# A change to a kernel

A Trainium2 kernel in raw Bass. Each change is traced through the code before it is run; then its result is given, and at the end why.

## The inputs

From the reference program:

~~~python
kernel_name = 'mk_gnn_preln_d4_gnn_r16_031f81'
~~~

The reference program's inputs, by name, type and shape:

~~~text
x: float32 [6250, 128]
src: int32 [100000]
dst: int32 [100000]
edge_attr_128: float32 [100000, 128]
L0_gnn_w1: float32 [128, 128]
L0_gnn_b1: float32 [128]
L0_gnn_w2: float32 [128, 128]
L0_gnn_b2: float32 [128]
L1_gnn_Wq: float32 [128, 128]
L1_gnn_bq: float32 [128]
L1_gnn_Wk: float32 [128, 128]
L1_gnn_bk: float32 [128]
L1_gnn_Wv: float32 [128, 128]
L1_gnn_bv: float32 [128]
L1_gnn_We: float32 [128, 128]
L1_gnn_Wskip: float32 [128, 128]
L1_gnn_bskip: float32 [128]
L1_gnn_Wbeta: float32 [384, 1]
L1_gnn_ln_gamma: float32 [128]
L1_gnn_ln_beta: float32 [128]
L2_gnn_W_neigh1: float32 [128, 128]
L2_gnn_b_neigh1: float32 [128]
L2_gnn_W_self1: float32 [128, 128]
L2_gnn_b_self1: float32 [128]
L2_gnn_W_neigh2: float32 [128, 128]
L2_gnn_b_neigh2: float32 [128]
L2_gnn_W_self2: float32 [128, 128]
L2_gnn_b_self2: float32 [128]
L3_gnn_W_src: float32 [128, 128]
L3_gnn_b_src: float32 [128]
L3_gnn_W_dst: float32 [128, 128]
L3_gnn_b_dst: float32 [128]
L3_gnn_W_edge: float32 [256, 128]
L3_gnn_b_edge: float32 [128]
L3_gnn_W_gate: float32 [384, 3]
L3_gnn_b_gate: float32 [3]
~~~

## The kernel

This version passes the check below. Parts that the changes do not touch are left out, as marked.

~~~python
import numpy as np
import concourse.bass as bass
from concourse import mybir
from contextlib import ExitStack, contextmanager
P = 128
NODES, EDGES, D = 6250, 100000, 128
HEADS = 8
HEAD_DIM = D // HEADS
BLOCKS = -(-NODES // P)
TAIL = NODES - (BLOCKS - 1) * P
TILES = -(-EDGES // P)
STEPS_MAX = TILES + BLOCKS - 1
# ... lines 13 to 18 left out
PAIRS = -(-TILES // 2)
# ... lines 20 to 25 left out
VBLOCKS = -(-(NODES + PAIRS + 1) // P)
VSTEPS = VBLOCKS + BLOCKS - 1
# ... lines 28 to 45 left out
GROUP = 7
GROUPS = BLOCKS // GROUP
# ... lines 48 to 64 left out
EPS = 1e-5
# ... lines 66 to 76 left out
BIASES = """L0_b2 L1_bq L1_bk L1_bv L1_bskip L1_gamma L1_beta L1_Wbeta_out L1_Wbeta_skip
# ... lines 78 to 96 left out
def pair_loop(engine, count, step):
    with engine.Fori(0, count // 2) as i:
        for s in range(2):
            step(i * 2 + s, s)
    for n in range(count // 2 * 2, count):
        step(n, n % 2)
class Chain:
    def __init__(self, engine, sem):
        self.engine, self.sem, self.count, self.turn = engine, sem, 0, None
    def after(self, instruction):
        instruction.then_inc(self.sem, 1)
        self.count += 1
        self.engine.wait_ge(self.sem, self.count if self.turn is None else self.turn + self.count)
# ... lines 110 to 118 left out
def program(nc, a, out):
    F32, I32, BF16 = mybir.dt.float32, mybir.dt.int32, mybir.dt.bfloat16
    ALU, ACT, AX = mybir.AluOpType, mybir.ActivationFunctionType, mybir.AxisListType
    PE, DVE, SP, ACTIVATION = (mybir.EngineType.PE, mybir.EngineType.DVE, mybir.EngineType.SP,
                               mybir.EngineType.Activation)
    ds = bass.ds
    with ExitStack() as ctx:
# ... lines 126 to 154 left out
        acc_flat = sb("acc", [P, BLOCKS * ATT_W])
        def by_block(flat, n=BLOCKS, width=D):
            return flat[:, 0:n * width].rearrange("p (b f) -> p b f", f=width)
        x, h, t, w, acc = (by_block(v) for v in (x_flat, h_flat, t_flat, w_flat, acc_flat))
        stat = sb("stat", [P, 8, BLOCKS])
        dinv, half_dinv, half_dinv2, inv_deg, root_deg = (
            sb(n, [P, BLOCKS]) for n in ("dinv", "half_dinv", "half_dinv2", "inv_deg", "root_deg"))
        logits_flat = sb("logits", [P, 2 * BLOCKS * 4])
# ... lines 163 to 189 left out
        w_logit = sb("w_logit", [P, 8])
# ... lines 191 to 222 left out
        halves = part(attr_t_flat, 0, (BLOCKS, 6))
# ... lines 224 to 243 left out
        before = sb("before", [P, CHUNKS], I32)
# ... lines 245 to 308 left out
        def sem(name):
            if name not in sems:
                sems[name] = ctx.enter_context(nc.semaphore(name))
            return sems[name]
# ... lines 313 to 322 left out
        def weight(name):
            return weights_once[:, WEIGHTS_ONCE.index(name), :] if name in WEIGHTS_ONCE else weights[:, WEIGHTS.index(name), :]
# ... lines 325 to 423 left out
        def pairs_dve(dve, chain):
# ... lines 425 to 452 left out
            nc.vector.tensor_tensor(v_begun, v_tops.unsqueeze(1).broadcast_to((P, PAIR_CHUNKS, VBLOCKS)),
                                    pair_small[:, 5, :].unsqueeze(2).broadcast_to((P, PAIR_CHUNKS, VBLOCKS)), ALU.is_ge).then_inc(sem("asked"), 1)
# ... lines 455 to 595 left out
        def v_steps_dve(dve, chain):
# ... lines 597 to 607 left out
            nc.vector.scalar_tensor_tensor(col(V_COUNT), col(V_LAST), 1.0, col(V_FIRST), ALU.add, ALU.subtract).then_inc(sem("asked"), 1)
            dve.wait_ge(sem("answered"), ANSWERED.index("v_summed") + 1)
            chain.after(nc.vector.tensor_tensor(col(V_START), banks(4)[:, 2 * BLOCKS:2 * BLOCKS + 1], col(V_COUNT), ALU.subtract))
            nc.vector.tensor_tensor(col(V_LEAD), col(V_FIRST), col(V_START), ALU.subtract).then_inc(sem("asked"), 1)
# ... lines 612 to 665 left out
        def split_act(act, j, source):
            def high(g):
                act.wait_ge(sem("source_ready"), j * GROUPS + g + 1)
                nc.scalar.activation(group(xs, g)[:, :, 0:D], group(source, g), ACT.Copy).then_inc(sem("high_ready"), 1)
            def middle(g):
                act.wait_ge(sem("left_ready"), j * GROUPS + g + 1)
                nc.scalar.activation(group(xs, g)[:, :, D:2 * D], group(left_over, g), ACT.Copy).then_inc(sem("middle_ready"), 1)
# ... lines 673 to 677 left out
        def split_dve(dve, j, source, make):
            def left(g):
                dve.wait_ge(sem("high_ready"), j * GROUPS + g + 1)
                nc.vector.tensor_tensor(group(left_over, g), group(source, g), group(xs, g)[:, :, 0:D], ALU.subtract).then_inc(sem("left_ready"), 1)
            def low(g):
                dve.wait_ge(sem("middle_ready"), j * GROUPS + g + 1)
                dve.wait_ge(sem("left_ready"), j * GROUPS + g + 1)
                nc.vector.tensor_tensor(group(xs, g)[:, :, 2 * D:SPLIT], group(left_over, g), group(xs, g)[:, :, D:2 * D],
                                        ALU.subtract).then_inc(sem("xs_ready"), 1)
# ... lines 687 to 693 left out
        def dense_pe(pe, j):
            def multiply(v, s, turn, first=False):
                wait(pe, sem("y_ready"), j * VBLOCKS + v - 1)
                at = banks(s)[:, 0:SPLIT]
                for hf in range(2):
                    pe.wait_ge(adj_in[2 * s + hf], 16 * (turn + j * (VBLOCKS // 2) + 1))
# ... lines 700 to 705 left out
            def combine(s, n, block):
                pe.wait_ge(sem("hot_v_ready"), j * VSTEPS + s + 1)
                if not isinstance(s, int) or s >= STEP_RING:
                    pe.wait_ge(sem("sum_added"), s + (j * VSTEPS - STEP_RING + 1))
                nc.tensor.matmul(combined(n), hot_v[:, n % STEP_RING, :], one(y, block), start=True, stop=True).then_inc(sem("summed"), 1)
            def combine_pair(v, first, n, blocks):
                pe.wait_ge(sem("y_ready"), v + j * VBLOCKS)
                for e in range(PAIR_STEPS):
                    combine(first + e, n + e, blocks[e])
            blocks = registers(PE, v_row, 0, PAIR_STEPS * (PEELED - LATER_V), VBLOCKS - 1)
# ... lines 716 to 719 left out
            with pe.Fori(PEELED // 2, VBLOCKS // 2) as i:
                blocks = registers(PE, v_row, i * 4 - 2 * LATER_V, 2 * PAIR_STEPS, VBLOCKS - 1)
                for s in range(2):
                    multiply(i * 2 + s, s, i)
# ... lines 724 to 738 stand in the diff
                dve.wait_ge(sem("y_high"), j * VBLOCKS + v + 1)
                dve.sem_inc(sem("turn"), 1)
                nc.vector.tensor_tensor(one(y, v), one(y, v), banks(s)[:, D:2 * D], ALU.add).then_inc(sem("y_middle"), 1)
                dve.wait_ge(sem("y_middle"), j * VBLOCKS + v + 1)
                dve.sem_inc(sem("turn"), 1)
                nc.vector.tensor_tensor(one(y, v), one(y, v), banks(s)[:, 2 * D:SPLIT], ALU.add).then_inc(sem("y_ready"), 1)
            def make_hots(first, n):
                for e in range(PAIR_STEPS):
                    nc.vector.tensor_tensor(hot_v[:, (n + e) % STEP_RING, :], iota[:], rel_v[:, ds(first + e, 1)].broadcast_to((P, P)),
                                            ALU.is_equal).then_inc(sem("hot_v_ready"), 1)
            def add_pair(first, n, blocks):
                for e in range(PAIR_STEPS):
                    dve.wait_ge(sem("summed"), j * VSTEPS + first + (e + 1))
                    wait(dve, sem("sum_added"), j * VSTEPS + first + e)
                    nc.vector.tensor_tensor(one(acc, blocks[e]), one(acc, blocks[e]), combined(n + e), ALU.add).then_inc(sem("sum_added"), 1)
            for v in range(LATER_V):
                take(v, v % 2)
            make_hots(0, 0)
            blocks = registers(DVE, b_row, 0, PAIR_STEPS, BLOCKS - 1)
            take(LATER_V, LATER_V % 2)
            make_hots(PAIR_STEPS, PAIR_STEPS)
            add_pair(0, 0, blocks)
            def turn(i, behind=lambda v: None):
                blocks = registers(DVE, b_row, i * 4 - 2 * LATER_V, 2 * PAIR_STEPS, BLOCKS - 1)
                for s in range(2):
                    take(i * 2 + s, s)
                    add_pair(i * 4 + (2 * s - 2 * LATER_V), 2 * s - 2 * LATER_V, blocks[2 * s:])
                    make_hots(i * 4 + (2 * s - 2 * LATER_V + PAIR_STEPS), 2 * s - 2 * LATER_V + PAIR_STEPS)
                    behind(i * 2 + s)
            def complete_at(v):
                dve.wait_ge(sem("sum_added"), j * VSTEPS + 2 * (v - LATER_V) + PAIR_STEPS)
                complete(v - EARLY_FROM)
            turns = (VBLOCKS if complete is None else EARLY_FROM) // 2
            with dve.Fori((LATER_V + 1) // 2, turns) as i:
                turn(i)
            for i in range(turns, VBLOCKS // 2):
                turn(i, complete_at)
            blocks = registers(DVE, b_row, VSTEPS - PAIR_STEPS, PAIR_STEPS, BLOCKS - 1)
            add_pair(VSTEPS - PAIR_STEPS, VSTEPS - PAIR_STEPS, blocks)
            dve.wait_ge(sem("sum_added"), (j + 1) * VSTEPS)
        def group(v, g):
            return v[:, ds(g * GROUP, GROUP), :]
        def group_nodes(v, g):
            return v[:, ds(g * GROUP, GROUP)].unsqueeze(2).broadcast_to((P, GROUP, D))
        LEFT_RING = 3
        left_ring = [part(work, (2 + k) * GROUP * D, (GROUP, D)) for k in range(LEFT_RING)]
        def split_products_act(act, j, products, ahead=lambda g: None):
            def high(g):
                nc.scalar.activation(group(xs, g)[:, :, 0:D], products.output(act, g, 0), ACT.Copy).then_inc(sem("high_ready"), 1)
            def middle(g):
                act.wait_ge(sem("left_ready"), j * GROUPS + g + 1)
                nc.scalar.activation(group(xs, g)[:, :, D:2 * D], left_ring[g % LEFT_RING], ACT.Copy).then_inc(sem("middle_ready"), 1)
# ... lines 791 to 802 left out
        def split_products_dve(dve, j, products):
            def left(g):
                dve.wait_ge(sem("high_ready"), j * GROUPS + g + 1)
                nc.vector.tensor_tensor(left_ring[g % LEFT_RING], products.output(dve, g, 0), group(xs, g)[:, :, 0:D],
                                        ALU.subtract).then_inc(sem("left_ready"), 1)
                dve.wait_ge(sem("left_ready"), j * GROUPS + g + 1)
                dve.sem_inc(sem("g_used"), 1)
            def low(g):
                dve.wait_ge(sem("middle_ready"), j * GROUPS + g + 1)
                nc.vector.tensor_tensor(group(xs, g)[:, :, 2 * D:SPLIT], left_ring[g % LEFT_RING], group(xs, g)[:, :, D:2 * D],
                                        ALU.subtract).then_inc(sem("xs_ready"), 1)
            for g in range(GROUPS):
                left(g)
                products.outputs[1][2](g, products.output(dve, g, 1)).then_inc(sem("g_used"), 1)
# ... lines 817 to 819 left out
        class Products:
# ... lines 821 to 830 left out
            def copy(self, act, g):
                act.wait_ge(sem("g_t"), self.src0 + g + 1)
                nc.scalar.activation(self.turned(g), banks(0, 2)[:, 0:GROUP * P].rearrange("p (b f) -> p b f", f=P),
                                     self.function).then_inc(sem("g_t_copied"), 1)
            def act(self, act, ahead=lambda g: None):
                ahead(0)
                ahead(1)
                for g in range(GROUPS):
                    self.copy(act, g)
                    if g + 2 < GROUPS:
                        ahead(g + 2)
            def pe(self, pe, sums=0):
                def turn(g):
                    pe.wait_ge(sem(self.event), g + 1)
                    wait(pe, sem("g_t_copied"), self.src0 + g)
                    for j in range(GROUP):
                        last = nc.tensor.transpose(banks(0, 2)[:, j * P:(j + 1) * P], self.source[:, g * GROUP + j, :], ident[:])
                    last.then_inc(sem("g_t"), 1)
                def multiply(g):
                    pe.wait_ge(sem("g_t_copied"), self.src0 + (g + 1 if self.event is not None else 0))
                    for o, (matrix, columns, _) in enumerate(self.outputs):
                        wait(pe, sem("g_used"), self.out0 + max(self.number(g, o) - OUT_SETS + 1, 0))
                        pe.sem_inc(sem("turn"), 1)
                        for j in range(GROUP):
                            last = nc.tensor.matmul(self.place(g, o)[:, j, 0:columns], self.turned(g)[:, j, :], matrix, start=True, stop=True)
                        last.then_inc(sem("g_out"), 1)
                if self.event is None:
                    for g in range(GROUPS):
                        multiply(g)
                    return
                turn(0)
                for g in range(GROUPS):
                    if g + 1 < GROUPS:
                        turn(g + 1)
                    if g == 0:
                        wait(pe, sem("sum_added"), sums)
                    multiply(g)
# ... lines 868 to 873 left out
                    take(g, self.output(dve, g, o)).then_inc(sem("g_used"), 1)
# ... lines 875 to 879 left out
        def with_bias(target, name):
            return lambda g, src: nc.vector.tensor_tensor(group(target, g), src, bias(name, GROUP), ALU.add)
        def onto(target):
            return lambda g, src: nc.vector.tensor_tensor(group(target, g), group(target, g), src, ALU.add)
        def onto_scaled(target, source, by, g):
            for j in range(GROUP):
                b = g * GROUP + j
# ... lines 887 to 893 stand in the diff
            wide = b_logit[:].unsqueeze(1).broadcast_to((P, GROUP, 8))
            nc.vector.tensor_tensor(group(logits_src, g), src[:, :, 0:4], wide[:, :, 0:4], ALU.add)
            return nc.vector.tensor_tensor(group(logits_dst, g), src[:, :, 4:8], wide[:, :, 4:8], ALU.add)
        def take_skip(g, src):
            return nc.vector.tensor_scalar(stat[:, 6, ds(g * GROUP, GROUP)], src[:, :, 0], b_skip_beta[:], None, ALU.add)
        p_l0 = Products("l0_ready", acc, [(weight("L0_w1"), D, take_l0)], ACT.Relu)
        p_qkv = Products("qkv_ready", h, [(weight("L1_Wk"), D, with_bias(acc, "L1_bk")), (weight("L1_Wv"), D, with_bias(w, "L1_bv"))],
                         turned=lambda g: group(t, g))
        p_q = Products(None, h, [(weight("L1_Wskip"), D, with_bias(h, "L1_bskip")), (w_skip_beta[:], 1, take_skip),
# ... lines 903 to 923 stand in the diff
                b = g * GROUP + j
# ... lines 925 to 941 stand in the diff
                    b = g * GROUP + j
                    last = nc.scalar.activation(target[:, ds(b, 1), :].rearrange("p b f -> p (b f)"),
                                                source[:, ds(b, 1), :].rearrange("p b f -> p (b f)"), function,
# ... lines 945 to 952 stand in the diff
        ATT_TURN0 = TURN0[ATT_PASS]
        RING2 = 2
        def part_weights(k, i, r):
# ... lines 956 to 961 left out
        UNROLLED = STRETCH_PARTS[0] // PARTS
        STORE_BACK, LOAD_BACK, WEIGHT_BACK, WEIGH_BACK, HOT_BACK, SUM_BACK, ADD_BACK = 3, 29, 30, 31, 31, 32, 33
# ... lines 964 to 984 left out
        def part_of(k, i, r, back):
            at = FIRST_PART[k] + r - back
            n = i * PARTS + at
            if isinstance(n, int):
                of = stretch_of(max(n, 0))
            else:
                of = k if back < UNROLLED * PARTS else k - 1
# ... lines 992 to 1026 left out
        def att_sp(sp, k):
            def step(i, r):
# ... lines 1029 to 1034 left out
                m, of, turn, rm = part_of(k, i, r, LOAD_BACK)
# ... lines 1036 to 1079 left out
        def weighed(engine, of, turn, r):
            engine.wait_ge(sem("exp_ready"), FIRST_PIECE[of + 1])
            engine.wait_ge(value_in[r], 32 * (turn + FIRST_PART[of] // PARTS + 1))
# ... lines 1083 to 1088 left out
        def att_pool(pool):
            pool.wait_ge(sem("table_out"), KV_TABLE)
            pool.wait_ge(sem("g_out"), p_qkv.out0 + p_qkv.number(GROUPS, 0))
# ... lines 1092 to 1100 left out
        def weights_act(act, m, of, turn, r):
            wait(act, sem("win_done"), (m - PARTS + 1) * U)
            act.sem_inc(sem("turn"), 1)
            act.wait_ge(sem("exp_ready"), FIRST_PIECE[of + 1])
            nc.scalar.activation(msg_att[:, r * U:(r + 1) * U, D:ATT_W], part_weights(of, turn, r), ACT.Copy).then_inc(sem("msg_weights"), 1)
        def hot_act(act, m, r):
# ... lines 1107 to 1109 left out
            nc.scalar.activation(hot_sum[:, r * U:(r + 1) * U, :], banks(1), ACT.Relu, bias=1.0, scale=-1.0).then_inc(sem("hot_by_act"), 1)
# ... lines 1111 to 1115 left out
        def att_act(act, k):
            def copy(n, r):
# ... lines 1118 to 1121 left out
                nc.scalar.activation(hot_t[:, r % RING2], banks(1), ACT.Relu, bias=1.0, scale=-1.0).then_inc(sem("att_copied"), 1)
            def step(i, r):
# ... lines 1124 to 1131 left out
                m, of, turn, rm = part_of(k, i, r, WEIGHT_BACK)
# ... lines 1133 to 1156 left out
        def job_act(act, k, name, g):
            piece = slice(g * U * P, (g + 1) * U * P)
            target, source = {
# ... lines 1160 to 1170 left out
            nc.scalar.activation(target, source, ACT.Copy).then_inc(sem("job_copied"), 1)
# ... lines 1172 to 1176 left out
        def tail_act(act):
            act.wait_ge(sem("exp_ready"), FIRST_PIECE[STRETCHES])
            for m in range(TAIL_PART, ALL_PARTS):
# ... lines 1180 to 1184 left out
                nc.scalar.activation(tail_hot(m).rearrange("p u n -> p (u n)"), banks(6 + m % TAIL_HOTS), ACT.Relu, bias=1.0, scale=-1.0).then_inc(sem("hot_by_act"), 1)
        def att_pe(pe, k):
# ... lines 1187 to 1230 left out
            def step(i, r):
                p = i * PARTS + r if k and isinstance(i, int) else None
                n, of, local, _ = part_of(k, i, r, 0)
# ... lines 1234 to 1243 left out
                m, of, local, rm = part_of(k, i, r, HOT_BACK)
# ... lines 1245 to 1285 left out
        def att_dve(dve, chain, k):
# ... lines 1287 to 1320 left out
            def step(i, r, pair=0, half=0):
                n, of, turn, rn = part_of(k, i, r, 2)
# ... lines 1323 to 1325 left out
                m, of, turn, rm = part_of(k, i, r, WEIGH_BACK)
# ... lines 1327 to 1456 left out
        def take_max(dve, chain, k):
            for g in range(RUN_PARTS[k]):
                dve.wait_ge(sem("job_copied"), job_number(k, "back", g) + 1)
                piece = slice(g * U * P, (g + 1) * U * P)
                nc.vector.tensor_tensor(scores[k % 2][:, piece], scores[k % 2][:, piece], resets_all[:, piece], ALU.subtract).then_inc(sem("turn_used"), 1)
# ... lines 1462 to 1470 left out
        def beta_act(act):
            act.wait_ge(sem("beta_dve"), 1)
            nc.scalar.activation(stat[:, 1, :], stat[:, 0, :], ACT.Exp, scale=-1.0).then_inc(sem("beta_exp"), 1)
        def att_end_dve(dve, chain):
            sums = by_block(acc_flat, BLOCKS, ATT_W)
            rz = part(edge_flat, 0, (BLOCKS, HEADS))
            def by_head(v, g):
                return group(v, g)[:, :, 0:D].rearrange("p b (h d) -> p b h d", h=HEADS)
            def normalise(g):
                nc.vector.tensor_tensor(by_head(w, g), by_head(sums, g), group(rz, g).unsqueeze(3).broadcast_to((P, GROUP, HEADS, HEAD_DIM)),
                                        ALU.mult).then_inc(sem("att_out"), 1)
            def weigh_out(g):
                dve.wait_ge(sem("att_out"), g + 1)
                nc.vector.tensor_tensor(group(h, g), group(w, g), bias("L1_Wbeta_out", GROUP), ALU.mult).then_inc(sem("out_weighed"), 1)
            def sum_out(g):
                dve.wait_ge(sem("out_weighed"), g + 1)
                nc.vector.tensor_reduce(stat[:, 0, ds(g * GROUP, GROUP)], group(h, g), AX.X, ALU.add).then_inc(sem("beta_out"), 1)
            chain.after(nc.vector.tensor_scalar(rz, sums[:, :, D:ATT_W], 0.5, None, ALU.max))
            chain.after(nc.vector.reciprocal(rz, rz))
# ... lines 1490 to 1497 left out
            nc.vector.tensor_tensor(stat[:, 0, :], stat[:, 0, :], stat[:, 6, :], ALU.add).then_inc(sem("beta_dve"), 1)
            dve.wait_ge(sem("h_moved"), 32)
            for g in range(GROUPS):
                nc.vector.tensor_tensor(group(t, g), group(t, g), group(w, g), ALU.subtract).then_inc(sem("mix_out"), 1)
            dve.wait_ge(sem("beta_exp"), 1)
            chain.after(nc.vector.tensor_scalar(stat[:, 1, :], stat[:, 1, :], 1.0, None, ALU.add))
            chain.after(nc.vector.reciprocal(stat[:, 2, :], stat[:, 1, :]))
            dve.sem_inc(sem("beta_dve"), 1)
            with chain.loop(GROUPS, 1) as g:
                dve.wait_ge(sem("mix_scaled"), g + 1)
# ... lines 1508 to 1514 stand in the diff
            def shift_rows(g):
                dve.wait_ge(sem("att_weighted"), g + 1)
                nc.vector.tensor_tensor(group(w, g), group(w, g), bias("L1_beta", GROUP), ALU.add).then_inc(sem("att_affine"), 1)
            def onto_x(g):
                dve.wait_ge(sem("att_affine"), g + 1)
                nc.vector.scalar_tensor_tensor(group(x, g), group(w, g), 0.0, group(x, g), ALU.max, ALU.add).then_inc(sem("x_mixed"), 1)
# ... lines 1521 to 1531 left out
        def scale_nodes(act, g, target, factor, event):
            for j in range(GROUP):
                b = g * GROUP + j
                at = target[:, ds(b, 1), :].rearrange("p b f -> p (b f)")
                last = nc.scalar.activation(at, at, ACT.Copy, scale=factor(b))
            last.then_inc(sem(event), 1)
        def mix_act(act):
            act.wait_ge(sem("beta_dve"), 2)
            with act.Fori(0, GROUPS) as g:
                act.wait_ge(sem("mix_out"), g + 1)
                act.sem_inc(sem("turn"), 1)
                scale_nodes(act, g, t, lambda b: stat[:, 2, ds(b, 1)], "mix_scaled")
# ... lines 1544 to 1548 left out
        def gate_pool(pool):
            for g in (GROUPS - 2, GROUPS - 1):
                pool.wait_ge(*gate_stored(g))
            pool.wait_ge(sem("g_out"), p_gate.out0 + p_gate.number(GROUPS, 0))
# ... lines 1553 to 1559 left out
        def gate_act(act):
# ... lines 1561 to 1563 left out
            def copy(i, r):
# ... lines 1565 to 1567 left out
                nc.scalar.activation(hot_t[:, r % RING2], banks(0), ACT.Relu, bias=1.0, scale=-1.0).then_inc(sem("gate_copied"), 1)
                if not isinstance(i, int) or i:
                    act.wait_ge(sem("win_done"), gate_sums.done0 + U * ((i - 1) * PARTS + r + 1))
                nc.scalar.activation(hot[:, r * U:(r + 1) * U, :], banks(1), ACT.Relu, bias=1.0, scale=-1.0).then_inc(sem("gate_copied"), 1)
# ... lines 1572 to 1606 left out
        def gate_dve(dve, chain):
            def logits(i, r):
# ... lines 1609 to 1616 left out
                nc.vector.tensor_tensor(z, z, gate_max[r % RING2].unsqueeze(2).broadcast_to((P, U, 4)),
                                        ALU.subtract).then_inc(sem("gate_in"), 1)
            def gates(i, r):
# ... lines 1620 to 1623 left out
                nc.vector.reciprocal(gate_max[r % RING2], gate_sum[r % RING2]).then_inc(sem("gate_step"), 1)
# ... lines 1625 to 1643 left out
            with dve.Fori(0, GROUPS) as g:
                nc.vector.tensor_tensor(group(sums, g), group(sums, g), group(sums2, g), ALU.add).then_inc(sem("gates_summed"), 1)
            with chain.loop(GROUPS, 1) as g:
# ... lines 1647 to 1652 left out
                nc.vector.tensor_tensor(group(x, g), at, group(w, g), ALU.add).then_inc(sem("out_ready"), 1)
# ... lines 1654 to 1659 left out
        def gate_end_pool(pool):
            sums = by_block(acc_flat, BLOCKS, GATE_W)
            with pool.Fori(0, GROUPS) as g:
# ... lines 1663 to 1668 left out
                pool.tensor_tensor(group(w, g), group(w, g), group(x, g), ALU.add).then_inc(sem("gate2_part"), 1)
# ... lines 1670 to 1685 left out
        def derived_dve(dve, chain):
# ... lines 1687 to 1690 left out
            def add(into, other, op=ALU.add):
                target = biases[:, BIASES.index(into), :]
# ... lines 1693 to 1711 left out
        def _(sp):
# ... lines 1713 to 1757 left out
            for g in range(GROUPS):
                sp.wait_ge(sem("g_used"), p_qkv.out0 + p_qkv.number(g, 1) + 1)
                for k, source in enumerate((acc, w)):
                    sp.dma_start(blocks_of(node_rows(tab_kv)[:, :, k * D:(k + 1) * D], g), blocks_of(source, g)).then_inc(sem("table_out"), 16)
            sp.wait_ge(sem("window_in"), 16 * 2)
            att_sp_begin(sp)
            sp.wait_ge(sem("g_used"), p_q.out0 + p_q.number(GROUPS, 0))
# ... lines 1765 to 1770 left out
            with nc.allow_non_contiguous_dma(reason="four logits of each node"):
                for g in range(GROUPS):
                    sp.wait_ge(sem("g_used"), p_gate.out0 + p_gate.number(g, 2) + 1)
                    for columns, source in ((slice(0, D), acc), (slice(D, KV), h), (slice(KV, GATE_ROW), logits_src)):
                        sp.dma_start(blocks_of(node_rows(tab_gate)[:, :, columns], g), blocks_of(source, g)).then_inc(gate_stored(g)[0], 16)
# ... lines 1776 to 1821 left out
            gate_pool(pool)
            gate_end_pool(pool)
        @block.scalar
# ... lines 1825 to 1831 stand in the diff
            dense_act(act, 0)
# ... lines 1833 to 1857 stand in the diff
        def _(pe):
            pe.wait_ge(sem("tiles_compared"), 1)
            for c in range(TILE_CHUNKS):
# ... lines 1861 to 1876 left out
                    last = nc.tensor.transpose(ps[:, at:at + P], edge_f[k][:, c, :], ident[:])
            last.then_inc(sem("rows_t"), 1)
            derived_pe(pe)
# ... lines 1880 to 1886 stand in the diff
            for k in range(STRETCHES):
                att_pe(pe, k)
            tail_pe(pe)
            p_sage1.pe(pe)
# ... lines 1891 to 1897 stand in the diff
        @block.vector
        def _(dve):
            chain = Chain(dve, sem("dve_chain"))
# ... lines 1901 to 1922 left out
            chain.after(nc.vector.tensor_tensor(tile_ends[:, 0, :], blk[:, 1, :], blk[:, 0, :], ALU.subtract))
            chain.after(nc.vector.tensor_scalar(setup[:, 1, :], tile_ends[:, 0, :], 1.0, None, ALU.add))
            chain.after(nc.vector.tensor_tensor_scan(setup[:, 2, :], setup[:, 1, :], setup[:, 3, :], 0.0, ALU.add, ALU.add))
            chain.after(nc.vector.tensor_tensor(setup[:, 2, :], setup[:, 2, :], setup[:, 1, :], ALU.subtract))
            chain.after(nc.vector.tensor_tensor(setup[:, 4, :], setup[:, 0, :], setup[:, 2, :], ALU.subtract))
            chain.after(nc.vector.tensor_copy(setup[:, 5, 0:1], setup[:, 4, 0:1]))
            chain.after(nc.vector.tensor_tensor(setup[:, 5, 1:TILES], setup[:, 4, 1:TILES], setup[:, 4, 0:TILES - 1], ALU.subtract))
# ... lines 1930 to 1938 left out
            chain.after(nc.vector.tensor_scalar(step_i[:, 2, :], step_f[:, 0, :], float(P), -float(P), ALU.mult, ALU.add))
            dve.sem_inc(sem("step_tables"), 1)
            same_dve(dve, chain, FIRST_BATCHES, BATCHES)
# ... lines 1942 to 1948 stand in the diff
                chain.after(nc.vector.tensor_tensor(next_rows[:, of_group, :], next_rows_i[:, of_group, :],
                                                    node_no[:, of_group].unsqueeze(2).broadcast_to((P, GROUP, P)), ALU.is_le))
                chain.after(nc.vector.tensor_reduce(up_to[:, of_group], next_rows[:, of_group, :], AX.X, ALU.add))
            chain.after(nc.vector.scalar_tensor_tensor(up_to, full_tiles, float(P), up_to, ALU.mult, ALU.add))
            nc.vector.tensor_scalar(up_to, up_to, float(EDGES), None, ALU.min).then_inc(sem("up_to"), 1)
            deg = stat[:, 0, :]
            dve.wait_ge(sem("up_to_before"), 1)
            chain.after(nc.vector.tensor_tensor(deg, up_to, banks(7)[:, 0:BLOCKS], ALU.subtract))
            chain.after(nc.vector.tensor_scalar(inv_deg[:], deg, 1.0, None, ALU.max))
            chain.after(nc.vector.reciprocal(inv_deg[:], inv_deg[:]))
            nc.vector.tensor_scalar(stat[:, 3, :], deg, 1.0, None, ALU.add).then_inc(sem("var_ready"), 1)
            chain.after(nc.vector.tensor_scalar(root_deg[:], deg, 1.0, None, ALU.add))
            rsqrt_dve(dve, chain, 1, dinv[:])
# ... lines 1962 to 1971 left out
            chain.after(nc.vector.tensor_tensor(edge_f[REL], edge_f[LAST], base, ALU.subtract))
# ... lines 1973 to 1995 left out
            chain.after(nc.vector.tensor_scalar(half_dinv[:], dinv[:], 0.5, None, ALU.mult))
            chain.after(nc.vector.tensor_tensor(half_dinv2[:], half_dinv[:], dinv[:], ALU.mult))
# ... lines 1998 to 2008 left out
            def scaled_rows(g):
                dve.wait_ge(sem("h0_ready"), g + 1)
                nc.vector.tensor_tensor(group(acc, g), group(t, g), group_nodes(dinv[:], g), ALU.mult).then_inc(sem("source_ready"), 1)
            split_dve(dve, 0, acc, scaled_rows)
            chain.after(nc.vector.tensor_tensor(t, t, by_node(root_deg[:]), ALU.mult))
            chain.after(nc.vector.tensor_tensor(acc, acc, t, ALU.add))
            dense_dve(dve, 0)
            def second_rows(g):
# ... lines 2017 to 2029 stand in the diff
                    if k < GROUPS:
                        nc.vector.tensor_tensor(group(x, k), group(x, k), group(h, k), ALU.add).then_inc(sem("x_added"), 1)
# ... lines 2032 to 2034 left out
            dve.sem_inc(sem("win_added"), TURN)
            for k in range(STRETCHES):
# ... lines 2037 to 2043 stand in the diff
            chain.after(nc.vector.tensor_tensor(x, x, bias("L2_bn2"), ALU.add))
            def first_layer(g):
                onto_scaled(t, lambda j: acc[:, g * GROUP + j, :], inv_deg, g).then_inc(sem("h3_ready"), 1)
            dense_dve(dve, 2, first_layer)
            first_layer(EARLY_GROUPS)
            split_products_dve(dve, 3, p_sage2)
            chain.after(nc.vector.memset(acc_flat[:, 0:BLOCKS * D], 0.0))
            def second_layer(g):
# ... lines 2052 to 2060 stand in the diff
                dve.wait_ge(*gate_stored(g))
                dve.sem_inc(sem("turn"), 1)
                for flat in (acc_flat, h_flat):
# ... lines 2064 to 2069 stand in the diff
            p_gate_dst.dve(dve)
            gate_dve(dve, chain)
def kernel(**inputs):
# ... lines 2073 to 2075 left out
    src, dst, attr = v["src"], v["dst"], v["edge_attr_128"]
    pad = TILES * P - EDGES
    dst_tiles = np.concatenate([dst, np.full(pad + P, NO_NODE, dst.dtype)]).reshape(TILES + 1, P)
    src_tiles = np.concatenate([src, np.zeros(pad, src.dtype)]).reshape(TILES, P)
# ... lines 2080 to 2082 left out
    stacked = {"L0_w1": v["L0_w1"], "L0_w2t": v["L0_w2"].T, "L1_Wq": v["L1_Wq"], "L1_Wk": v["L1_Wk"], "L1_Wv": v["L1_Wv"],
               "L1_We": v["L1_We"], "L1_Wskip": v["L1_Wskip"], "L2_Wn1t": v["L2_W_neigh1"].T, "L2_Ws1t": v["L2_W_self1"].T,
               "L2_Wn2t": v["L2_W_neigh2"].T, "L2_Ws2t": v["L2_W_self2"].T, "L3_Wsrc": v["L3_W_src"], "L3_Wdst": v["L3_W_dst"],
# ... lines 2086 to 2091 left out
    arrays = {
# ... lines 2093 to 2104 left out
        "bias_cols": np.stack([v["L0_b1"], v["L3_b_src"], v["L3_b_dst"], v["L3_b_edge"]], axis=1),
# ... lines 2106 to 2115 left out
~~~

## The check

Each version is built for the chip and then run in the instruction-level simulator with its race detector on. The run must end, and the outputs must be finite and agree with the reference within bounds. A version can fail by a data race, a semaphore race, a deadlock, NaN or inf, wrong values, a read of memory that it has not written, or a refusal by the build. The simulator fills memory that was never written with NaN and refuses most reads of bytes that still belong to an earlier tile.

## Change 1, to the kernel above

~~~diff
--- before.py
+++ after.py
@@ -724,15 +724,23 @@
                     combine_pair(i * 2 + s, i * 4 + (2 * s - 2 * LATER_V), 2 * s - 2 * LATER_V, blocks[2 * s:])
             blocks = registers(PE, v_row, VSTEPS - PAIR_STEPS, PAIR_STEPS, VBLOCKS - 1)
             combine_pair(VBLOCKS, VSTEPS - PAIR_STEPS, VSTEPS - PAIR_STEPS, blocks)
-        def dense_act(act, j):
+        def dense_act(act, j, behind_sums=None):
             def high(v, s):
                 act.wait_ge(sem("adj_used"), j * HALVES + v * 2 + 2)
                 act.sem_inc(sem("turn"), 1)
                 nc.scalar.activation(one(y, v), banks(s)[:, 0:D], ACT.Copy).then_inc(sem("y_high"), 1)
-            pair_loop(act, VBLOCKS, high)
+            if behind_sums is None:
+                pair_loop(act, VBLOCKS, high)
+                return
+            pair_loop(act, NORM_AT + 1 - (NORM_AT + 1) % 2, high)
+            for v in range(NORM_AT + 1 - (NORM_AT + 1) % 2, VBLOCKS):
+                high(v, v % 2)
+                if v == NORM_AT + 1:
+                    behind_sums()
         BLOCK_BEHIND = LATER_V + (BEHIND + 1) // 2
         EARLY_GROUPS = GROUPS - 1
         EARLY_FROM = VBLOCKS - EARLY_GROUPS
+        NORM_AT = EARLY_FROM + GROUPS // 2
         assert EARLY_FROM % 2 == 0 and (EARLY_GROUPS * GROUP - 1) + BLOCK_BEHIND <= EARLY_FROM
         def dense_dve(dve, j, complete=None):
             def take(v, s):
@@ -887,7 +895,7 @@
                 last = nc.vector.scalar_tensor_tensor(target[:, b, :], source(j), by[:, b:b + 1], target[:, b, :], ALU.mult, ALU.add)
             return last
         def take_l0(g, src):
-            return onto_scaled(x, lambda j: src[:, j, :], half_dinv, g)
+            return nc.vector.tensor_tensor(group(x, g), group(x, g), src, ALU.add)
         def take_queries(g, src):
             return nc.vector.scalar_tensor_tensor(group(t, g), src, 1.0 / HEAD_DIM ** 0.5, bias("L1_bq", GROUP), ALU.mult, ALU.add)
         def take_logits(g, src):
@@ -903,21 +911,23 @@
                                  (weight("L1_Wq"), D, take_queries)], turned=lambda g: group(t, g))
         p_sage1 = Products("h2_ready", acc, [(weight("L2_Wn1t"), D, None), (weight("L2_Ws1t"), D, with_bias(t, "L2_bn1"))])
         p_sage2 = Products("h3_ready", t, [(weight("L2_Wn2t"), D, None), (weight("L2_Ws2t"), D, onto(x))], ACT.Relu)
-        p_gate = Products("gate_ready", h, [(weight("L3_Wsrc"), D, with_bias(acc, "L3_b_src")), (w_logit[:], 8, take_logits),
+        p_gate = Products("gate_ready", acc, [(weight("L3_Wsrc"), D, with_bias(acc, "L3_b_src")), (w_logit[:], 8, take_logits),
                                             (weight("L3_Wedge_src"), D, lambda g, src: nc.vector.tensor_copy(group(h, g), src))],
                           turned=lambda g: group(t, g))
         p_gate_dst = Products(None, h, [(weight("L3_Wedge_dst"), D, with_bias(w, "L3_b_edge")), (weight("L3_Wdst"), D, with_bias(t, "L3_b_dst"))],
                               turned=lambda g: group(t, g))
-        def root_act(act, m):
+        NORM_GROUPS = GROUPS // 2 + 1
+        NORM_FIRST, NORM_LATER = slice(0, NORM_GROUPS * GROUP), slice(NORM_GROUPS * GROUP, BLOCKS)
+        def root_act(act, m, of=slice(0, BLOCKS)):
             act.wait_ge(sem("var_ready"), m + 1)
-            nc.scalar.activation(stat[:, 4, :], stat[:, 3, :], ACT.Sqrt).then_inc(sem("root_ready"), 1)
-        def rsqrt_dve(dve, chain, m, result):
+            nc.scalar.activation(stat[:, 4, of], stat[:, 3, of], ACT.Sqrt).then_inc(sem("root_ready"), 1)
+        def rsqrt_dve(dve, chain, m, result, of=slice(0, BLOCKS)):
             dve.wait_ge(sem("root_ready"), m + 1)
-            chain.after(nc.vector.reciprocal(stat[:, 5, :], stat[:, 4, :]))
-            chain.after(nc.vector.tensor_tensor(stat[:, 6, :], stat[:, 5, :], stat[:, 5, :], ALU.mult))
-            chain.after(nc.vector.tensor_tensor(stat[:, 6, :], stat[:, 6, :], stat[:, 3, :], ALU.mult))
-            chain.after(nc.vector.tensor_scalar(stat[:, 6, :], stat[:, 6, :], -0.5, 1.5, ALU.mult, ALU.add))
-            chain.after(nc.vector.tensor_tensor(result, stat[:, 5, :], stat[:, 6, :], ALU.mult))
+            chain.after(nc.vector.reciprocal(stat[:, 5, of], stat[:, 4, of]))
+            chain.after(nc.vector.tensor_tensor(stat[:, 6, of], stat[:, 5, of], stat[:, 5, of], ALU.mult))
+            chain.after(nc.vector.tensor_tensor(stat[:, 6, of], stat[:, 6, of], stat[:, 3, of], ALU.mult))
+            chain.after(nc.vector.tensor_scalar(stat[:, 6, of], stat[:, 6, of], -0.5, 1.5, ALU.mult, ALU.add))
+            chain.after(nc.vector.tensor_tensor(result, stat[:, 5, of], stat[:, 6, of], ALU.mult))
         late_halves = part(logits_flat, 0, (BLOCKS, 6))
         def norm_stats(source, g, halves=halves):
             for j in range(GROUP):
@@ -925,17 +935,21 @@
                 last = nc.vector.bn_stats(halves[:, ds(b, 1), :].rearrange("p b k -> p (b k)"),
                                           source[:, ds(b, 1), :].rearrange("p b f -> p (b f)"))
             last.then_inc(sem("stats_done"), 1)
-        def norm_end(dve, chain, norm, m, halves=halves):
-            dve.wait_ge(sem("stats_done"), GROUPS * (norm + 1))
-            mean_even, sq_even, mean_odd, sq_odd = (halves[:, :, k] for k in (1, 2, 4, 5))
-            chain.after(nc.vector.tensor_tensor(stat[:, 0, :], mean_even, mean_odd, ALU.subtract))
-            chain.after(nc.vector.tensor_tensor(stat[:, 2, :], sq_even, sq_odd, ALU.add))
-            chain.after(nc.vector.tensor_tensor(stat[:, 0, :], stat[:, 0, :], stat[:, 0, :], ALU.mult))
-            chain.after(nc.vector.tensor_scalar(stat[:, 2, :], stat[:, 2, :], 1.0 / D, EPS, ALU.mult, ALU.add))
-            nc.vector.scalar_tensor_tensor(stat[:, 3, :], stat[:, 0, :], 0.25, stat[:, 2, :], ALU.mult, ALU.add).then_inc(sem("var_ready"), 1)
-            chain.after(nc.vector.tensor_tensor(stat[:, 1, :], mean_even, mean_odd, ALU.add))
-            rsqrt_dve(dve, chain, m, stat[:, 7, :])
-            nc.vector.scalar_tensor_tensor(stat[:, 2, :], stat[:, 1, :], -0.5, stat[:, 7, :], ALU.mult, ALU.mult).then_inc(sem("norm_ready"), 1)
+        def norm_vars(dve, chain, stats, halves=halves, of=slice(0, BLOCKS)):
+            dve.wait_ge(sem("stats_done"), stats)
+            mean_even, sq_even, mean_odd, sq_odd = (halves[:, of, k] for k in (1, 2, 4, 5))
+            chain.after(nc.vector.tensor_tensor(stat[:, 0, of], mean_even, mean_odd, ALU.subtract))
+            chain.after(nc.vector.tensor_tensor(stat[:, 2, of], sq_even, sq_odd, ALU.add))
+            chain.after(nc.vector.tensor_tensor(stat[:, 0, of], stat[:, 0, of], stat[:, 0, of], ALU.mult))
+            chain.after(nc.vector.tensor_scalar(stat[:, 2, of], stat[:, 2, of], 1.0 / D, EPS, ALU.mult, ALU.add))
+            nc.vector.scalar_tensor_tensor(stat[:, 3, of], stat[:, 0, of], 0.25, stat[:, 2, of], ALU.mult, ALU.add).then_inc(sem("var_ready"), 1)
+            chain.after(nc.vector.tensor_tensor(stat[:, 1, of], mean_even, mean_odd, ALU.add))
+        def norm_scales(dve, chain, m, of=slice(0, BLOCKS)):
+            rsqrt_dve(dve, chain, m, stat[:, 7, of], of)
+            nc.vector.scalar_tensor_tensor(stat[:, 2, of], stat[:, 1, of], -0.5, stat[:, 7, of], ALU.mult, ALU.mult).then_inc(sem("norm_ready"), 1)
+        def norm_end(dve, chain, stats, m, halves=halves, of=slice(0, BLOCKS)):
+            norm_vars(dve, chain, stats, halves, of)
+            norm_scales(dve, chain, m, of)
         def norm_rows(norm, source, function, event):
             def rows_of(act, g, target):
                 for j in range(GROUP):
@@ -945,8 +959,8 @@
                                                 bias=stat[:, 2, ds(b, 1)], scale=stat[:, 7, ds(b, 1)])
                 last.then_inc(sem(event), 1)
             return rows_of
-        def norm_act(act, norm, source, target, function, event):
-            act.wait_ge(sem("norm_ready"), norm + 1)
+        def norm_act(act, norm, ready, source, target, function, event):
+            act.wait_ge(sem("norm_ready"), ready)
             with act.Fori(0, GROUPS) as g:
                 norm_rows(norm, source, function, event)(act, g, target)
         TAIL_PART = ALL_PARTS - SUM_LAG
@@ -1508,7 +1522,7 @@
                 dve.sem_inc(sem("turn"), 1)
                 chain.after(nc.vector.tensor_tensor(group(w, g), group(w, g), group(t, g), ALU.add))
                 norm_stats(w, g)
-            norm_end(dve, chain, 2, 3)
+            norm_end(dve, chain, 3 * GROUPS, 4)
             def scale_rows(g):
                 dve.wait_ge(sem("att_normed"), g + 1)
                 nc.vector.tensor_tensor(group(w, g), group(w, g), bias("L1_gamma", GROUP), ALU.mult).then_inc(sem("att_weighted"), 1)
@@ -1825,7 +1839,7 @@
         def _(act):
             counts_act(act)
             root_act(act, 0)
-            norm_act(act, 0, x, t, ACT.Relu, "h0_ready")
+            norm_act(act, 0, 1, x, t, ACT.Relu, "h0_ready")
             root_act(act, 1)
             node_ends_act(act)
             split_act(act, 0, acc)
@@ -1833,25 +1847,34 @@
             split_act(act, 1, acc)
             dense_act(act, 1)
             p_l0.act(act)
-            root_act(act, 2)
+            root_act(act, 2, NORM_FIRST)
             act.wait_ge(sem("norm_ready"), 2)
-            p_qkv.act(act, lambda g: norm_rows(1, x, ACT.Relu, "qkv_ready")(act, g, h))
+            def qkv_rows(g):
+                if g == NORM_GROUPS:
+                    root_act(act, 3, NORM_LATER)
+                    act.wait_ge(sem("norm_ready"), 3)
+                norm_rows(1, x, ACT.Relu, "qkv_ready")(act, g, h)
+            p_qkv.act(act, qkv_rows)
             for k in range(STRETCHES):
                 att_act(act, k)
             tail_act(act)
             beta_act(act)
             mix_act(act)
-            root_act(act, 3)
-            norm_act(act, 2, w, w, ACT.Identity, "att_normed")
             root_act(act, 4)
-            act.wait_ge(sem("norm_ready"), 4)
+            norm_act(act, 2, 4, w, w, ACT.Identity, "att_normed")
+            root_act(act, 5)
+            act.wait_ge(sem("norm_ready"), 5)
             split_products_act(act, 2, p_sage1, lambda g: norm_rows(3, x, ACT.Relu, "h2_ready")(act, g, acc))
             dense_act(act, 2)
             split_products_act(act, 3, p_sage2)
-            dense_act(act, 3)
-            root_act(act, 5)
-            act.wait_ge(sem("norm_ready"), 5)
-            p_gate.act(act, lambda g: norm_rows(4, x, ACT.Relu, "gate_ready")(act, g, h))
+            dense_act(act, 3, lambda: root_act(act, 6, NORM_FIRST))
+            act.wait_ge(sem("norm_ready"), 6)
+            def gate_norm_rows(g):
+                if g == NORM_GROUPS:
+                    root_act(act, 7, NORM_LATER)
+                    act.wait_ge(sem("norm_ready"), 7)
+                norm_rows(4, x, ACT.Relu, "gate_ready")(act, g, acc)
+            p_gate.act(act, gate_norm_rows)
             gate_act(act)
             gate_end_act(act)
         @block.tensor
@@ -1880,7 +1903,7 @@
             pe.wait_ge(sem("cols_ready"), 1)
             dense_pe(pe, 0)
             dense_pe(pe, 1)
-            p_l0.pe(pe)
+            p_l0.pe(pe, 2 * VSTEPS)
             p_qkv.pe(pe)
             p_q.pe(pe)
             pe.wait_ge(sem("g_used"), p_q.out0 + p_q.number(GROUPS, 0))
@@ -1891,7 +1914,7 @@
             dense_pe(pe, 2)
             p_sage2.pe(pe, 3 * VSTEPS)
             dense_pe(pe, 3)
-            p_gate.pe(pe)
+            p_gate.pe(pe, 4 * VSTEPS)
             p_gate_dst.pe(pe)
             pe.wait_ge(sem("g_used"), p_gate_dst.out0 + p_gate_dst.number(GROUPS, 0))
             gate_pe(pe)
@@ -1942,7 +1965,7 @@
             dve.wait_ge(sem("x_in"), 32)
             with dve.Fori(0, GROUPS) as g:
                 norm_stats(x, g)
-            norm_end(dve, chain, 0, 0)
+            norm_end(dve, chain, GROUPS, 0)
             for g in range(GROUPS):
                 of_group = slice(g * GROUP, (g + 1) * GROUP)
                 dve.wait_ge(sem("next_in"), 16 * BLOCKS)
@@ -2017,13 +2040,17 @@
                 nc.vector.tensor_tensor(group(acc, g), group(acc, g), group_nodes(half_dinv2[:], g), ALU.mult).then_inc(sem("source_ready"), 1)
             split_dve(dve, 1, acc, second_rows)
             chain.after(nc.vector.tensor_tensor(acc, acc, t, ALU.add))
-            dense_dve(dve, 1)
-            dve.sem_inc(sem("l0_ready"), GROUPS)
+            def halved(g):
+                nc.vector.tensor_tensor(group(acc, g), group(acc, g), group_nodes(half_dinv[:], g), ALU.mult).then_inc(sem("l0_ready"), 1)
+            dense_dve(dve, 1, halved)
+            halved(EARLY_GROUPS)
             def l0_stats(g):
                 dve.wait_ge(sem("g_used"), p_l0.out0 + g + 1)
                 norm_stats(x, g)
+                if g == NORM_GROUPS - 1:
+                    norm_end(dve, chain, GROUPS + NORM_GROUPS, 2, of=NORM_FIRST)
             p_l0.dve(dve, behind=l0_stats)
-            norm_end(dve, chain, 1, 2)
+            norm_end(dve, chain, 2 * GROUPS, 3, of=NORM_LATER)
             p_qkv.dve(dve)
             def residual(g):
                 for k in ((0, 1) if g == 0 else (g + 1,)):
@@ -2037,7 +2064,7 @@
                 att_dve(dve, chain, k)
             tail_dve(dve, chain)
             att_end_dve(dve, chain)
-            norm_end(dve, chain, 3, 4)
+            norm_end(dve, chain, 4 * GROUPS, 5)
             dve.sem_inc(sem("dense_open"), 2)
             split_products_dve(dve, 2, p_sage1)
             chain.after(nc.vector.memset(acc_flat[:, 0:BLOCKS * D], 0.0))
@@ -2052,9 +2079,12 @@
                 onto_scaled(x, lambda j: acc[:, g * GROUP + j, :], inv_deg, g).then_inc(sem("mean_added"), 1)
                 dve.wait_ge(sem("mean_added"), g + 1)
                 norm_stats(x, g, late_halves)
+                if EARLY_FROM + g == NORM_AT:
+                    norm_vars(dve, chain, 4 * GROUPS + NORM_GROUPS, late_halves, NORM_FIRST)
+                if EARLY_FROM + g == NORM_AT + 1:
+                    norm_scales(dve, chain, 6, NORM_FIRST)
             dense_dve(dve, 3, second_layer)
             second_layer(EARLY_GROUPS)
-            norm_end(dve, chain, 4, 5, late_halves)
             zero_col = small[:, 0, 10 * U:10 * U + 1]
             chain.after(nc.vector.memset(zero_col, 0.0))
             def zero(g):
@@ -2064,6 +2094,8 @@
                     nc.vector.tensor_copy(flat[:, ds(g * GROUP * D, GROUP * D)], zero_col.broadcast_to((P, GROUP * D))).then_inc(sem("gate_zeroed"), 1)
             for g in range(GROUPS):
                 p_gate.outputs_dve(dve, g)
+                if g == 0:
+                    norm_end(dve, chain, 5 * GROUPS, 7, late_halves, NORM_LATER)
                 if g:
                     zero(g - 1)
             zero(GROUPS - 1)
~~~

### Trace

1. Hunks in order.
 - `dense_act` gains `behind_sums`; `NORM_AT` is new (ACT order, `y_high`, `var_ready`).
 - `take_l0` becomes a plain add onto x.
 - `p_gate` reads acc instead of h.
 - `NORM_GROUPS`, `NORM_FIRST`, `NORM_LATER` are new; `root_act` and `rsqrt_dve` take a column slice of `stat`.
 - `norm_end` is split into `norm_vars` and `norm_scales` (halves, `stat`, `var_ready`, `norm_ready`, `stats_done`).
 - `norm_act` takes an explicit `ready`, and norm 2 is renumbered.
 - The ACT block has split roots in `qkv_rows` and `gate_norm_rows`.
 - PE: `p_l0.pe` and `p_gate.pe` wait for sums.
 - DVE: `halved` runs inside dense 1; `l0_stats` has a first-half norm; `second_layer` has first-half vars and scales; the later half of the gate norm moves behind `p_gate.outputs_dve(dve, 0)`.

2. Constants. BLOCKS = 49, TAIL = 106, GROUPS = 7, TILES = 782, PAIRS = 391, VBLOCKS = ceil(6642/128) = 52. EARLY_GROUPS = 6, EARLY_FROM = 46, NORM_AT = 49. NORM_GROUPS = 4, so NORM_FIRST is blocks 0..27 and NORM_LATER is blocks 28..48.

3. Semaphore numbers. `var_ready` reaches 1 (norm 0), 2 (degree), 3 and 4 (norm 1 halves), 5 (norm 2), 6 (norm 3), 7 and 8 (gate halves). `root_act` is called with m = 0, 1, 2, 3, 4, 5, 6, 7, each waiting for m+1, and the DVE m values are the same. `norm_ready` reaches 1, 2, 3, 4, 5, 6, 7, and ACT waits for 1, 2, 3, 4, 5, 6, 7. `stats_done` targets are 7, 11, 14, 21, 28, 32 and 35, each the number of groups done by then. All agree.

4. Does `dense_act(act, 3, ...)` hang? `pair_loop` covers v = 0..49, then v = 50, then `behind_sums`, then v = 51. `root_act(6)` needs `var_ready` 7, which comes from `norm_vars` in `second_layer(3)` at v = 49. That needs only highs up to 49. `norm_scales` at v = 50 needs `root_ready` 7, and `take(50)` is fed by `high(50)`, issued before the root. No cycle.

5. Is the l0 rescaling equal? The old form was x += half_dinv * (relu(acc) W). The new one is relu(half_dinv * acc) W, with half_dinv positive and one value per node, so it is equal up to rounding. `halved(g)` for g = 0..5 runs at v = 46..51 behind the `sum_added` wait of `complete_at`; `halved(6)` follows `dve.wait_ge(sem("sum_added"), (j + 1) * VSTEPS)`. Seven increments of `l0_ready` match `turn(g)`'s g+1.

6. PSUM: p_l0's `turn(0)` may now start while DVE still adds sums. It writes `banks(0, 2)`; PE's closing `combine_pair(VBLOCKS, ...)` has waited for all `y_ready`, so the dense reads of banks 0 and 1 are over. Output places wait for `sum_added` 2 * VSTEPS, and for the gate 4 * VSTEPS. The address of `combined` is left out.

7. Does the qkv split hang? DVE sits in `norm_end(..., 3, of=NORM_LATER)` until `root_ready` 4, which ACT gives in `qkv_rows(4)`, after `copy(2)`. `copy(2)` needs PE `turn(2)`, which follows `multiply(0)`. With numbers 0 and 1, `multiply(0)` asks `out0 + max(number - OUT_SETS + 1, 0)`; for two or more sets this is out0, reached when l0 is consumed. OUT_SETS is left out; a transposed group takes two of eight banks, so three sets fit. No cycle follows from the printed lines.

8. x and `stat` during the overlap: ACT reads x groups 0..3 and `stat` rows 2 and 7, columns 0..27, while DVE writes x groups 4..6 and columns 28..48. These are disjoint. Group 4 waits for `norm_ready` 3.

9. acc as the gate source. ACT writes acc groups 0..3 after `norm_ready` 6, given at v = 50, by which time `second_layer(0..3)` has read them: `mean_added` was waited for, and `complete_at` required their sums. Group 4 waits for `norm_ready` 7, after dense 3 ends. Output 0 writes acc group g only after `g_out`, hence after PE transposed that group. `zero(g - 1)` waits for `gate_stored` and touches an older group. This closes.

10. Who else touches the statistics between `second_layer(6)` and the moved `norm_end`? `late_halves = part(logits_flat, 0, (BLOCKS, 6))` covers floats 0..293 of `logits_flat`, which holds 2 * 49 * 4 = 392. NORM_LATER's entries are floats 28*6 = 168 to 293. Now `p_gate.outputs_dve(dve, 0)` runs before `norm_end(dve, chain, 5 * GROUPS, 7, late_halves, NORM_LATER)`, and its second output is `take_logits`, writing `group(logits_src, 0)` and `group(logits_dst, 0)`.

11. Where do those two writes land? The definitions are left out. The buffer size is exactly two tables of 49 x 4, and `take_logits` adds the eight columns in two instructions to two tables, which fits two consecutive tables of 196 floats. Then one table's group 0 is floats 0..27 (blocks 0..4, already consumed) and the other's is 196..223. The latter lies in blocks 32..37 of `late_halves`, inside NORM_LATER and unread. An interleaved [49, 8] layout would end group 0 at float 55 and miss it, but one add would then have done.

12. Is anything ordering write and read? `take_logits` ends with `.then_inc(sem("g_used"), 1)`. `norm_vars` waits only for `stats_done` 35, met by the last `bn_stats`. Its first instruction reads `halves[:, of, 1]` and `halves[:, of, 4]`, overlapping 196..223. No DVE wait for `g_used` is printed between them. The third output's `g_out` comes from PE, whose first multiplies do not wait for those `g_used` increments. The Trainium skill's Vector engine page says the pipeline drain does not make a same-engine read after write safe without a semaphore, though an intervening op removed staleness where measured. The kernel waits for such pairs everywhere through `chain.after`. This is an unordered access pair, and the data is wrong besides: logits replace means and squared sums of six blocks.

13. Did the old order avoid it? The removed `norm_end(dve, chain, 4, 5, late_halves)` stood before every `p_gate` output, with `chain.after` on its reads of the halves. Moving it removed that protection. The first-half norm is unaffected: `norm_vars` reads blocks 0..27 during dense 3.

14. Weighing. Numbering, deadlock, PSUM and acc reuse close as far as printed lines show. The remaining fault is the logits table overlaying unread statistics. It occurs on every schedule if the two tables are consecutive, and the race detector should meet the unordered write and read before outputs are compared; wrong values stand second. The forecast is a data race on `logits_flat`.

Verdict before the run: it fails with a data race (chance of passing: 14 in 100).

### Result

The version failed with a data race.

~~~text
RaceCondition: Single-core race (core 0)
READ(logits) without proper synchronization with prior op WRITE(logits) which is DVE instruction #5359, but this READ is only synchronized with DVE instructions through #5356.
Prior Instruction I-59003 : DVE TensorTensor out=[dt.float32@logits_set+196:[[392, 128], [1, 28]]] in=[dt.float32@ps_set+2052:[[4096, 128], [128, 7], [1, 4]], dt.float32@b_logit_set+4:[[8, 128], [0, 7], [1, 4]]] op=AluOpType.add  update:S[g_used]++1
Current Instruction I-59008 : DVE TensorTensor wait:S[stats_done]>=35 out=[dt.float32@stat_set+28:[[392, 128], [1, 21]]] in=[dt.float32@logits_set+169:[[392, 128], [6, 21]], dt.float32@logits_set+172:[[392, 128], [6, 21]]] op=AluOpType.subtract  update:S[dve_chain]++1
~~~

## Trying a fix

Steps 10 to 12 found this fault. I-59003 is `take_logits` of group 0 writing `logits` from float 196; I-59008 reads from 169 and 172, six apart, for 21 blocks, after only `stats_done` 35. A repair must finish the statistics' reads before `p_gate.outputs_dve(dve, 0)`; only `norm_scales` needs the late place.

~~~diff
--- before.py
+++ after.py
@@ -2086,4 +2086,5 @@
             dense_dve(dve, 3, second_layer)
             second_layer(EARLY_GROUPS)
+            norm_vars(dve, chain, 5 * GROUPS, late_halves, NORM_LATER)
             zero_col = small[:, 0, 10 * U:10 * U + 1]
             chain.after(nc.vector.memset(zero_col, 0.0))
@@ -2096,5 +2097,5 @@
                 p_gate.outputs_dve(dve, g)
                 if g == 0:
-                    norm_end(dve, chain, 5 * GROUPS, 7, late_halves, NORM_LATER)
+                    norm_scales(dve, chain, 7, NORM_LATER)
                 if g:
                     zero(g - 1)
~~~

All reads of `late_halves` now end in `chain.after` or precede a chained instruction before any logits write, and `norm_scales` reads only `stat`. The counts stay: `var_ready` 8 merely comes earlier, and ACT still serves it in `gate_norm_rows(4)`, after `copy(2)`, which needs no later DVE output than group 0's. Columns 28 to 48 stay apart from the ones ACT reads. The remaining risk is a later fault in the reuse of acc that this race hid. Chance of passing: 88 in 100.

The patched version passed the check.

The run confirms that the early `norm_vars` and late `norm_scales` close the race and complete with right values; the patched version was not run on a chip. The patch cures the fault and keeps the root wait behind group 0's outputs, but gives up placing the variance arithmetic there. The cause's "A repair must finish the statistics' reads" is too strong: separate memory for `late_halves` would also do, untested here.

## Why change 1 failed

The deciding rule is that a VectorE read of what an earlier VectorE instruction wrote needs a wait or an explicit drain between them; the message reports the missing synchronization, and the Trainium skill's Vector engine page says that the pipeline drain does not make such a read safe. Before the change, the whole `norm_end` stood ahead of every `p_gate` output, so the statistics were used up first. A wait alone would leave logits in their place. By the code a chip would normalise blocks 32 to 37 wrongly too (not run).

The trace in hindsight. The forecast was right, and for the real cause. Steps 10 to 12 decided it, but step 12 overstates one thing: the kernel does not wait for such pairs everywhere through `chain.after`; printed pairs also wait on their own semaphores, such as `left_ready`, `att_out` and `mean_added`. Step 11 inferred two consecutive tables, as their definitions are left out; the message's `logits_set+196` with 28 floats fits that. Steps 7 and 12 leaned on unprinted lines, such as `OUT_SETS`; the patched version, which keeps the split roots and acc as gate source, shows no fault there in the simulator. The address of `combined` in step 6 stays unprinted. Wrong values, the trace's second fault, do not show in the patched version, since the statistics are consumed before the logits arrive.

To carry over. When a computation is moved later past other writers, compare the float ranges of its scratch view with everything written in between through other names for the same buffer. A missing wait and a lost value are separate faults there, and a wait cures only the first: the second needs the reads to come before the overwrite, or separate memory.
